# A change to a kernel

A Trainium2 kernel in Tile for eight cores. Each change is traced through the code before it is run; then its result is given, and at the end why.

## The inputs

From the reference program:

~~~python
kernel_name = 'mk_recurrent_d1_jaxref_r8_281d79'
~~~

The reference program's inputs, by name, type and shape, before any split over the cores:

~~~text
L0_attn_x: bfloat16 [16, 256, 128]
L0_attn_Wq: bfloat16 [128, 128]
L0_attn_Aq: bfloat16 [128, 8]
L0_attn_Bq: bfloat16 [8, 128]
L0_attn_Wk: bfloat16 [128, 128]
L0_attn_Ak: bfloat16 [128, 8]
L0_attn_Bk: bfloat16 [8, 128]
L0_attn_Wv: bfloat16 [128, 128]
L0_attn_Av: bfloat16 [128, 8]
L0_attn_Bv: bfloat16 [8, 128]
L0_attn_Wp: bfloat16 [128, 128]
L0_ffn_W1: bfloat16 [8, 128, 512]
L0_ffn_b1: bfloat16 [8, 512]
L0_ffn_W2: bfloat16 [8, 512, 128]
L0_ffn_b2: bfloat16 [8, 128]
L0_ffn_Wr: bfloat16 [128, 8]
L0_ffn_br: bfloat16 [8]
~~~

## The kernel

This version passes the check below.

~~~python
import numpy as np
import ml_dtypes
import concourse.bass as bass
import concourse.tile as tile
from concourse import mybir
from concourse.libnrt import PhysicalAddress, get_dma_mask_from_physical, logical_to_physical_core_id
BF = mybir.dt.bfloat16
F16 = mybir.dt.float16
F32 = mybir.dt.float32
ACTF = mybir.ActivationFunctionType
OP = mybir.AluOpType
AX = mybir.AxisListType
NEG = -1.0e30
MROW = 11
MSC = 64.0
def input_shard_spec():
    return {"L0_attn_x": (("core_a", "core_b", "hbm"), None, None)}
def _bc(ap, axis, n):
    shape = list(ap.shape)
    shape[axis] = n
    return ap.broadcast_to(shape)
def _consts():
    ident = np.eye(128)
    mask = np.where(np.arange(128)[None, :] > np.arange(128)[:, None], NEG, 0.0)
    psel = np.zeros((128, 512))
    for g in range(4):
        for r in range(4):
            for d in range(8):
                psel[(4 * g + r) * 8 + d, g * 128 + 32 * r + d] = 1.0
    jt = np.zeros((128, 256))
    for p in range(128):
        if p % 32 in (8, 9, 10):
            jt[p] = np.arange(256)
        if p % 32 == MROW:
            jt[p] = MSC
    start = 2.0 ** (-(2.0 ** (-(4 - 3))))
    slopes = [np.float32(start * start**i) for i in range(16)]
    al = np.zeros((128, 4), np.float32)
    for g in range(4):
        for r in range(4):
            s = np.float32(slopes[4 * g + r])
            for k in range(3):
                part = np.float32(s.astype(ml_dtypes.bfloat16))
                al[32 * r + 8 + k, g] = -part
                s = np.float32(s - part)
    rank = np.tile(8.0 - np.arange(8), (128, 1))
    return np.concatenate([ident, mask, mask, mask.T, mask.T, psel, jt, al, rank], axis=1).astype(ml_dtypes.bfloat16)
def kernel(tc, ins, outs):
    nc = tc.nc
    x_d = ins["L0_attn_x"]
    out = outs[0]
    cb_np = _consts()
    cb_d = nc.inline_tensor(cb_np, name="cb")
    NCB = cb_np.shape[1]
    with (
        tc.sbuf_pool(name="s", bufs=1) as s,
        tc.sbuf_pool(name="w", bufs=2) as w,
        tc.psum_pool(name="pa", bufs=2) as pa,
        tc.psum_pool(name="pf", bufs=2) as pf,
        tc.psum_pool(name="py", bufs=1) as py,
        tc.psum_pool(name="pm", bufs=1) as pm,
    ):
        x = s.tile([128, 2, 2, 128], BF, name="x")
        nc.sync.dma_start(out=x[:], in_=x_d[:, :, :].rearrange("b (p c) d -> p b c d", c=2))
        cb = s.tile([128, NCB], BF, name="cb")
        nc.scalar.dma_start(out=cb[:], in_=cb_d[:, :])
        la = s.tile([128, 3, 32], BF, name="la")
        nc.vector.memset(la[:], 0.0)
        wqkv = s.tile([128, 3, 128], BF, name="wqkv")
        wp = s.tile([128, 128], BF, name="wp")
        lb = s.tile([128, 128], BF, name="lb")
        aeng = [nc.sync, nc.scalar, nc.gpsimd]
        beng = [nc.sync, nc.scalar, nc.gpsimd]
        for i, n in enumerate("qkv"):
            aeng[i].dma_start(out=la[:, i, 0:8], in_=ins["L0_attn_A" + n][:, :])
            beng[i].dma_start(out=lb[32 * i : 32 * i + 8, :], in_=ins["L0_attn_B" + n][:, :])
            (nc.sync, nc.scalar, nc.sync)[i].dma_start(out=wqkv[:, i], in_=ins["L0_attn_W" + n][:, :])
        wr = s.tile([128, 8], BF, name="wr")
        nc.gpsimd.dma_start(out=wr[:], in_=ins["L0_ffn_Wr"][:, :])
        br = s.tile([128, 8], BF, name="br")
        nc.gpsimd.dma_start(out=br[:], in_=_bc(ins["L0_ffn_br"][:].unsqueeze(0), 0, 128))
        b1 = s.tile([8, 512], BF, name="b1")
        nc.sync.dma_start(out=b1[:], in_=ins["L0_ffn_b1"][:, :])
        b2 = s.tile([8, 128], BF, name="b2")
        nc.scalar.dma_start(out=b2[:], in_=ins["L0_ffn_b2"][:, :])
        w1 = s.tile([128, 8, 512], BF, name="w1")
        w2 = s.tile([128, 8, 4, 128], BF, name="w2")
        for h in range(2):
            es = slice(4 * h, 4 * h + 4)
            nc.sync.dma_start(out=w1[:, es], in_=ins["L0_ffn_W1"][es].rearrange("e d h -> d e h"))
            nc.sync.dma_start(out=w2[:, es], in_=ins["L0_ffn_W2"][es].rearrange("e (p c) d -> p e c d", c=4))
        nc.sync.dma_start(out=wp[:], in_=ins["L0_attn_Wp"][:, :])
        ident = cb[:, 0:128]
        mask2 = cb[:, 128:384].rearrange("p (n c) -> p n c", c=128)
        maskT2 = cb[:, 384:640].rearrange("p (n c) -> p n c", c=128)
        psel = cb[:, 640:1152]
        jt = cb[:, 1152:1408]
        alb = cb[:, 1408:1412]
        rank = cb[:, 1412:1420]
        tiny = s.tile([128, 4], F32, name="tiny")
        mhalf = s.tile([128, 4], F32, name="mhalf")
        wz = s.tile([128, 512], BF, name="wz")
        nc.vector.memset(tiny[:], 1.0)
        nc.vector.memset(wz[:], 0.0)
        nc.gpsimd.memset(mhalf[:], -0.5)
        tiny2 = s.tile([128, 4], F32, name="tiny2")
        nc.gpsimd.tensor_tensor(tiny2[:], tiny[:], mhalf[:], OP.pow)
        tiny3 = s.tile([128, 4], F32, name="tiny3")
        nc.scalar.activation(tiny3[:], tiny[:], ACTF.Exp)
        pz = py.tile([128, 512], F32, name="pz", tag="y")
        for _ in range(8):
            nc.tensor.matmul(pz[:], wz[:, 0:128], wz[:], start=True, stop=True)
        al = s.tile([128, 4], F32, name="al")
        nc.vector.tensor_copy(al[:], alb)
        st = s.tile([128, 4, 6], F32, name="st")
        mv = s.tile([128, 4, 2], F32, name="mv")
        rstd = s.tile([128, 4], F32, name="rstd")
        xn = s.tile([128, 4, 128], F16, name="xn")
        xc = x[:].rearrange("p b c d -> p (b c) d")
        for c in range(4):
            nc.vector.bn_stats(st[:, c], xc[:, c])
        for c in range(4):
            nc.vector.bn_aggr(mv[:, c], st[:, c])
        ve = s.tile([128, 4], F32, name="ve")
        nc.vector.tensor_scalar(ve[:], mv[:, :, 1], 1e-5, None, OP.add)
        nc.gpsimd.tensor_tensor(rstd[:], ve[:], mhalf[:], OP.pow)
        for c in range(4):
            nc.vector.tensor_scalar(xn[:, c], xc[:, c], mv[:, c, 0:1], rstd[:, c : c + 1], OP.subtract, OP.mult)
        xT = s.tile([128, 4, 128], BF, name="xT")
        pt = pf.tile([128, 4, 128], BF, name="pt", tag="f")
        for c in range(4):
            nc.tensor.transpose(pt[:, c], xc[:, c], ident)
        nc.scalar.copy(xT[:], pt[:])
        aT = s.tile([96, 128], BF, name="aT")
        ps = pf.tile([96, 128], BF, name="paT", tag="f")
        nc.tensor.transpose(ps[:], la[:].rearrange("p n r -> p (n r)"), ident)
        nc.scalar.activation(aT[:], ps[:], ACTF.Copy, scale=2.0)
        pab = pa.tile([128, 2, 512], F32, name="pab", tag="a")
        pav = pm.tile([128, 128], F32, name="pav", tag="m")
        for i in range(3):
            dst = pab[:, i, 0:128] if i < 2 else pav[:]
            nc.tensor.matmul(dst, aT[32 * i : 32 * i + 8, :], lb[32 * i : 32 * i + 8, :], start=True, stop=True)
        we = s.tile([128, 3, 128], F16, name="we")
        nc.vector.tensor_tensor(we[:, 0:2], pab[:, :, 0:128], wqkv[:, 0:2], OP.add)
        nc.vector.tensor_tensor(we[:, 2], pav[:], wqkv[:, 2], OP.add)
        xnT = s.tile([128, 2, 256], F16, name="xnT")
        ptn = pm.tile([128, 2, 2, 128], F32, name="ptn", tag="m")
        for c in range(4):
            nc.tensor.matmul(ptn[:, c // 2, c % 2], xn[:, c], ident, start=True, stop=True)
        pw = pa.tile([128, 2, 512], F32, name="pw", tag="a")
        nc.tensor.matmul(pw[:, 0], we[:, 0], psel, start=True, stop=True)
        nc.tensor.matmul(pw[:, 1], we[:, 1], psel, start=True, stop=True)
        pwv = pf.tile([128, 128], F32, name="pwv", tag="f")
        nc.tensor.matmul(pwv[:], we[:, 2], ident, start=True, stop=True)
        wqT = s.tile([128, 512], F16, name="wqT")
        wkT = s.tile([128, 512], F16, name="wkT")
        wvT = s.tile([128, 128], F16, name="wvT")
        nc.scalar.activation(wqT[:], pw[:, 0], ACTF.Copy, scale=1.0 / np.sqrt(8.0))
        nc.scalar.copy(wkT[:], pw[:, 1])
        nc.scalar.copy(wvT[:], pwv[:])
        nc.scalar.copy(xnT[:, 0].rearrange("d (p c) -> d p c", c=2), ptn[:, 0].rearrange("d c p -> d p c"))
        nc.vector.tensor_copy(xnT[:, 1].rearrange("d (p c) -> d p c", c=2), ptn[:, 1].rearrange("d c p -> d p c"))
        xnT2 = xnT[:].rearrange("d b t -> d (b t)")
        qT, kT = [], []
        for g in range(4):
            ps = pa.tile([128, 2, 512], F32, name="pqk", tag="a")
            nc.tensor.matmul(ps[:, 0], wqT[:, g * 128 : g * 128 + 128], xnT2, start=True, stop=True)
            nc.tensor.matmul(ps[:, 1], wkT[:, g * 128 : g * 128 + 128], xnT2, start=True, stop=True)
            qg = s.tile([128, 2, 256], F16, name=f"qT{g}")
            nc.scalar.activation(qg[:].rearrange("p b t -> p (b t)"), ps[:, 0], ACTF.Identity, bias=al[:, g : g + 1])
            kg = s.tile([128, 2, 256], F16, name=f"kT{g}")
            nc.vector.tensor_tensor(
                kg[:], ps[:, 1].rearrange("p (b t) -> p b t", b=2), _bc(jt.unsqueeze(1), 1, 2), OP.add
            )
            qT.append(qg)
            kT.append(kg)
        ones = s.tile([128, 128], BF, name="ones")
        nc.gpsimd.memset(ones[:], 1.0)
        nm = [s.tile([128, 2, 4, 32], BF, name=f"nm{b}") for b in range(2)]
        mT = [s.tile([128, 2, 128], F16, name=f"mT{i}") for i in range(4)]
        for b in range(2):
            nc.gpsimd.memset(nm[b][:], 0.0)
        prl = pm.tile([128, 5, 8], F32, name="prl", tag="m")
        for c in range(4):
            nc.tensor.matmul(prl[:, c], xT[:, c], wr[:], start=True, stop=True)
        nc.tensor.matmul(prl[:, 4], ones[:], wr[:], start=True, stop=True)
        lg = s.tile([128, 5, 8], F32, name="lg")
        nc.vector.tensor_copy(lg[:], prl[:])
        lgc = s.tile([128, 4, 8], F32, name="lgc")
        nc.vector.tensor_tensor(lgc[:], _bc(mv[:, :, 0:1], 2, 8), _bc(lg[:, 4:5], 1, 4), OP.mult)
        nc.vector.tensor_tensor(lgc[:], lg[:, 0:4], lgc[:], OP.subtract)
        nc.vector.tensor_tensor(lgc[:], lgc[:], _bc(rstd[:].unsqueeze(2), 2, 8), OP.mult)
        nc.vector.tensor_tensor(lgc[:], lgc[:], _bc(br[:].unsqueeze(1), 1, 4), OP.add)
        lmx = s.tile([128, 4], F32, name="lmx")
        nc.vector.tensor_reduce(lmx[:], lgc[:], axis=AX.X, op=OP.max)
        eqm = s.tile([128, 4, 8], F32, name="eqm")
        nc.vector.tensor_tensor(eqm[:], lgc[:], _bc(lmx[:].unsqueeze(2), 2, 8), OP.is_equal)
        nc.vector.tensor_tensor(eqm[:], eqm[:], _bc(rank.unsqueeze(1), 1, 4), OP.mult)
        idx = s.tile([128, 4], BF, name="idx")
        nc.vector.tensor_reduce(idx[:], eqm[:], axis=AX.X, op=OP.max)
        pidx = pm.tile([128, 2, 2, 128], F32, name="pidx", tag="m")
        for c in range(4):
            nc.tensor.matmul(
                pidx[:, c // 2, c % 2], _bc(idx[:, c : c + 1], 1, 128), ident, start=True, stop=True
            )
        idxb = s.tile([128, 2, 256], BF, name="idxb")
        for b in range(2):
            nc.scalar.copy(idxb[:, b].rearrange("d (p c) -> d p c", c=2), pidx[:, b].rearrange("d c p -> d p c"))
        b1T = s.tile([128, 4, 8], F32, name="b1T")
        xm = s.tile([128, 8, 512], BF, name="xm")
        idxb2 = idxb[:].rearrange("d b t -> d (b t)")
        def ffn_bias():
            ps = pf.tile([128, 4, 8], F32, name="pb1", tag="f")
            b1v = b1[:].rearrange("e (p c) -> e p c", c=4)
            for c in range(4):
                nc.tensor.matmul(ps[:, c], b1v[:, :, c], ident[0:8, 0:8], start=True, stop=True)
            nc.scalar.copy(b1T[:], ps[:])
        def ffn_mask(e):
            mk = w.tile([128, 512], BF, name="mk")
            nc.vector.tensor_scalar(mk[:], idxb2, float(8 - e), None, OP.is_equal)
            nc.gpsimd.tensor_tensor(xm[:, e], mk[:], xnT2, OP.mult)
        v1 = s.tile([128, 4, 16, 9], F16, name="v1")
        nc.gpsimd.memset(v1[:], 1.0)
        def vproj():
            ps = pm.tile([128, 4, 128], F32, name="pv", tag="m")
            for c in range(4):
                nc.tensor.matmul(ps[:, c], xnT2[:, c * 128 : c * 128 + 128], wvT[:], start=True, stop=True)
            nc.scalar.copy(v1[:, :, :, 0:8], ps[:].rearrange("p c (h d) -> p c h d", d=8))
        wpT = s.tile([128, 128], BF, name="wpT")
        def wp_prep():
            ps = pf.tile([128, 128], BF, name="pwp", tag="f")
            nc.tensor.transpose(ps[:], wp[:], ident)
            nc.scalar.activation(wpT[:], ps[:], ACTF.Copy, scale=0.5)
        yT = py.tile([128, 512], F32, name="yT", tag="y")
        hq = []
        def ffn_up(n):
            e, c = divmod(n, 4)
            w1v = w1[:, e].rearrange("d (p c) -> d p c", c=4)
            ps = pf.tile([128, 512], F32, name="ph", tag="f")
            nc.tensor.matmul(ps[:], w1v[:, :, c], xm[:, e], start=True, stop=True)
            h = w.tile([128, 512], BF, name="h", bufs=4)
            if n % 5 < 3:
                nc.scalar.activation(h[:], ps[:], ACTF.Relu, bias=b1T[:, c, e : e + 1])
            else:
                nc.vector.tensor_scalar(h[:], ps[:], b1T[:, c, e : e + 1], 0.0, OP.add, OP.max)
            hq.append((e, c, h))
        def ffn_down():
            e, c, h = hq.pop(0)
            nc.tensor.matmul(yT[:], w2[:, e, c], h[:], start=(e == 0 and c == 0), stop=False)
            if e == 7 and c == 3:
                ob = _bc(ones[0:8, 0:1], 1, 512)
                nc.tensor.matmul(yT[:], b2[:], ob, start=False, stop=True)
        mx = [s.tile([128, 4, 4, 3], F32, name=f"mx{b}") for b in range(2)]
        def rows(n):
            b, g, rr = n // 8, (n // 2) % 4, n % 2
            return b, g, rr
        def pass1(n):
            b, g, rr = rows(n)
            S = pa.tile([128, 2, 512], F32, name="S", tag="a")
            for k in range(2):
                r = 2 * rr + k
                q = qT[g][32 * r : 32 * r + MROW, b]
                kk = kT[g][32 * r : 32 * r + MROW, b]
                nc.tensor.matmul(S[:, k, 0:128], q[:, 0:128], kk[:, 0:128], start=True, stop=False, skip_group_check=True)
                nc.tensor.matmul(S[:, k, 128:384], q[:, 128:256], kk[:, 0:256], start=False, stop=False, skip_group_check=True)
            for k in range(2):
                dg = S[:, k].rearrange("p (n c) -> p n c", c=128)[:, 0:4:2][:, 0:2]
                nc.tensor.matmul(dg, ident, mask2, start=False, stop=True, skip_group_check=True)
            nc.vector.tensor_reduce(
                mx[b][:, g, 2 * rr : 2 * rr + 2, :],
                S[:, :, 0:384].rearrange("p k (n c) -> p k n c", c=128),
                axis=AX.X,
                op=OP.max,
            )
        def fold(b, hf):
            i = 2 * b + hf
            gs = slice(2 * hf, 2 * hf + 2)
            nmv = nm[b][:, :, :, gs].rearrange("p q r g -> p q g r")
            nc.vector.tensor_copy(nmv[:, 0], mx[b][:, gs, :, 0])
            nc.vector.tensor_tensor(nmv[:, 1], mx[b][:, gs, :, 1], mx[b][:, gs, :, 2], OP.max)
            ps = pf.tile([128, 2, 128], BF, name="pmT", tag="f")
            for q in range(2):
                nc.tensor.transpose(ps[:, q], nm[b][:, q].rearrange("p r i -> p (r i)"), ident)
            nc.scalar.activation(mT[i][:], ps[:], ACTF.Copy, scale=-1.0 / MSC)
            for g in range(2 * hf, 2 * hf + 2):
                nc.sync.dma_start(
                    out=qT[g][MROW : MROW + 97 : 32, b], in_=mT[i][g : g + 97 : 32].rearrange("p q t -> p (q t)")
                )
        o = s.tile([128, 2, 2, 128], BF, name="o")
        oT = s.tile([128, 2, 256], BF, name="oT")
        pend = {}
        po = {}
        def pass2(n):
            b, g, rr = rows(n)
            S = pa.tile([128, 2, 512], F32, name="S", tag="a")
            for k in range(2):
                r = 2 * rr + k
                q = qT[g][32 * r : 32 * r + MROW + 1, b]
                kk = kT[g][32 * r : 32 * r + MROW + 1, b]
                nc.tensor.matmul(S[:, k, 0:256], kk[:, 0:128], q[:, 0:256], start=True, stop=False, skip_group_check=True)
                nc.tensor.matmul(S[:, k, 256:384], kk[:, 128:256], q[:, 128:256], start=False, stop=False, skip_group_check=True)
            for k in range(2):
                dg = S[:, k].rearrange("p (n c) -> p n c", c=128)[:, 0:4:2][:, 0:2]
                nc.tensor.matmul(dg, ident, maskT2, start=False, stop=True, skip_group_check=True)
            P = w.tile([128, 2, 384], F16, name="P", bufs=3)
            nc.scalar.activation(P[:], S[:, :, 0:384], ACTF.Exp)
            pend[n] = P
        def pv(n):
            b, g, rr = rows(n)
            P = pend.pop(n)
            if n % 8 == 0:
                po[b] = pm.tile([128, 2, 16, 9], F32, name="po", tag="m")
            p = po[b]
            for k in range(2):
                hh = 4 * g + 2 * rr + k
                nc.tensor.matmul(p[:, 0, hh], P[:, k, 0:128], v1[:, 2 * b, hh], start=True, stop=True, skip_group_check=True)
                nc.tensor.matmul(p[:, 1, hh], P[:, k, 128:256], v1[:, 2 * b, hh], start=True, stop=False, skip_group_check=True)
                nc.tensor.matmul(p[:, 1, hh], P[:, k, 256:384], v1[:, 2 * b + 1, hh], start=False, stop=True, skip_group_check=True)
        def norm(b):
            p = po[b]
            rc = w.tile([128, 2, 16], F32, name="rc")
            nc.vector.reciprocal(rc[:], p[:, :, :, 8])
            nc.vector.tensor_tensor(
                o[:, b].rearrange("p q (h d) -> p q h d", d=8), p[:, :, :, 0:8], _bc(rc[:].unsqueeze(3), 3, 8), OP.mult
            )
            pt = pf.tile([128, 2, 128], BF, name="poT", tag="f")
            for qb in range(2):
                nc.tensor.transpose(pt[:, qb], o[:, b, qb], ident)
            nc.vector.tensor_copy(oT[:, b], pt[:].rearrange("d q t -> d (q t)"))
        th = s.tile([128, 512], F32, name="th")
        gT = s.tile([128, 2, 256], BF, name="gT")
        gt = s.tile([128, 2, 2, 128], BF, name="gt")
        def gate():
            nc.scalar.activation(th[:], yT[:], ACTF.Tanh, scale=0.5)
            nc.vector.scalar_tensor_tensor(gT[:].rearrange("d b t -> d (b t)"), th[:], 1.0, yT[:], OP.add, OP.mult)
            pt = pf.tile([128, 2, 2, 128], BF, name="pgt", tag="f")
            for b in range(2):
                gv = gT[:, b].rearrange("d (p c) -> d p c", c=2)
                for c in range(2):
                    nc.tensor.transpose(pt[:, b, c], gv[:, :, c], ident)
            nc.vector.tensor_copy(gt[:], pt[:])
        res = s.tile([128, 2, 2, 128], BF, name="res")
        orow = out[:, :, :].rearrange("b (p c) d -> p b (c d)", c=2)
        def final(b):
            ps = pf.tile([128, 2, 128], F32, name="pao", tag="f")
            ov = oT[:, b].rearrange("d (p c) -> d p c", c=2)
            for c in range(2):
                nc.tensor.matmul(ps[:, c], ov[:, :, c], wpT[:], start=True, stop=True)
            t = w.tile([128, 2, 128], F32, name="t")
            nc.vector.tensor_tensor(t[:], ps[:], gt[:, b], OP.mult)
            nc.vector.tensor_tensor(res[:, b], t[:], x[:, b], OP.add)
        every = s.tile([128, 7, 2, 256], BF, name="every")
        SK = 6
        nf = 0
        ffn_bias()
        for e in range(8):
            ffn_mask(e)
        for i in range(16 + SK + 1):
            if i < 16:
                pass1(i)
            if SK <= i < 16 + SK:
                pass2(i - SK)
            if i == 0:
                vproj()
            for _ in range(2):
                if nf < 32 and i >= 1:
                    ffn_up(nf)
                    nf += 1
                    if len(hq) > 2:
                        ffn_down()
            if nf == 32:
                while hq:
                    ffn_down()
            if i - SK - 1 >= 0:
                pv(i - SK - 1)
            if i < 16 and i % 4 == 3:
                fold(i // 8, (i // 4) % 2)
            if i == 2:
                wp_prep()
            if i == 3:
                nc.gpsimd.memset(every[:], 0.0)
            if i == SK + 8:
                norm(0)
            if i == 18:
                gate()
                final(0)
        norm(1)
        final(1)
        groups = [list(range(8))]
        with tc.collective(replica_groups=groups, shared_outs=[every[:]], sems=2) as cc:
            for b in range(2):
                for arm in tc.SwitchCoreId([mybir.EngineType.Pool], n=256):
                    base = arm.logical - arm.logical % 8
                    rank_ = arm.logical % 8
                    phys0 = logical_to_physical_core_id(base, arm.node_id_4) % 128
                    if rank_ == 0:
                        inc = 0
                        for r in range(1, 8):
                            ph = logical_to_physical_core_id(base + r, arm.node_id_4) % 128
                            inc += bin(get_dma_mask_from_physical(ph, phys0)).count("1")
                        cc.wait_entry_barrier(synchronizes=[every[:]])
                        cc.wait_inc(cc.sems[b], inc, acquire=[every[:]])
                    else:
                        me = int(arm) % 128
                        pa0 = PhysicalAddress.from_phys(phys0)
                        cc.remote_dma(
                            every[:, rank_ - 1, b],
                            res[:, b].rearrange("p c d -> p (c d)"),
                            remote_sem=cc.sems[b],
                            pid=pa0.pnc,
                            routing_id=pa0.rid,
                            dma_engine_mask=get_dma_mask_from_physical(me, phys0),
                        )
        nc.sync.dma_start(out=orow[:, 0:2], in_=res[:].rearrange("p b c d -> p b (c d)"))
        ev = every[:].rearrange("p r b f -> p (r b) f")
        nc.sync.dma_start(out=orow[:, 2:9], in_=ev[:, 0:7])
        nc.scalar.dma_start(out=orow[:, 9:16], in_=ev[:, 7:14])
~~~

## The check

Each version is built for the chip and then run in the instruction-level simulator with its race detector on. The run must end, and the outputs must be finite and agree with the reference within bounds. A version can fail by a data race, a semaphore race, a deadlock, NaN or inf, wrong values, a read of memory that it has not written, or a refusal by the build. The simulator fills memory that was never written with NaN and refuses most reads of bytes that still belong to an earlier tile. Tile gives a tile its slot at its first write; tiles of one tag take their slots in the order in which the code first writes them, while other ready work may be reordered; a deadlock over slots is found when the kernel is built. The race detector takes semaphore waits and drains, with what follows from them, as order. Queue order serves between TensorE's matmuls and transposes, except in the row-tile case below; on another engine it does not order a compute instruction's write after an earlier compute instruction's read, whatever the distance. It also counts as data races, when nothing orders them, two engines on one PSUM bank and 32-partition quadrant, reads included; two matmuls from different row tiles of one tiling mode into one bank and quadrant; and two Pool instructions in which different Q7 cores both read or both write the same 16 partitions, the cores being counted from each operand's start partition. A wait on an engine's compute instruction covers its earlier compute instructions. Most reads of SBUF or PSUM bytes last written under another tensor's name are refused, padding included.

## Change 1, to the kernel above

~~~diff
--- before.py
+++ after.py
@@ -22,11 +22,6 @@
 def _consts():
     ident = np.eye(128)
     mask = np.where(np.arange(128)[None, :] > np.arange(128)[:, None], NEG, 0.0)
-    psel = np.zeros((128, 512))
-    for g in range(4):
-        for r in range(4):
-            for d in range(8):
-                psel[(4 * g + r) * 8 + d, g * 128 + 32 * r + d] = 1.0
     jt = np.zeros((128, 256))
     for p in range(128):
         if p % 32 in (8, 9, 10):
@@ -44,14 +39,17 @@
                 al[32 * r + 8 + k, g] = -part
                 s = np.float32(s - part)
     rank = np.tile(8.0 - np.arange(8), (128, 1))
-    return np.concatenate([ident, mask, mask, mask.T, mask.T, psel, jt, al, rank], axis=1).astype(ml_dtypes.bfloat16)
+    return (
+        np.concatenate([ident, al, rank], axis=1).astype(ml_dtypes.bfloat16),
+        np.concatenate([jt, mask, mask.T], axis=1).astype(ml_dtypes.bfloat16),
+    )
 def kernel(tc, ins, outs):
     nc = tc.nc
     x_d = ins["L0_attn_x"]
     out = outs[0]
-    cb_np = _consts()
+    ca_np, cb_np = _consts()
+    ca_d = nc.inline_tensor(ca_np, name="ca")
     cb_d = nc.inline_tensor(cb_np, name="cb")
-    NCB = cb_np.shape[1]
     with (
         tc.sbuf_pool(name="s", bufs=1) as s,
         tc.sbuf_pool(name="w", bufs=2) as w,
@@ -61,57 +59,60 @@
         tc.psum_pool(name="pm", bufs=1) as pm,
     ):
         x = s.tile([128, 2, 2, 128], BF, name="x")
-        nc.sync.dma_start(out=x[:], in_=x_d[:, :, :].rearrange("b (p c) d -> p b c d", c=2))
-        cb = s.tile([128, NCB], BF, name="cb")
-        nc.scalar.dma_start(out=cb[:], in_=cb_d[:, :])
+        ca = s.tile([128, 140], BF, name="ca")
+        cb = s.tile([128, 512], BF, name="cb")
         la = s.tile([128, 3, 32], BF, name="la")
-        nc.vector.memset(la[:], 0.0)
+        lb = s.tile([128, 128], BF, name="lb")
         wqkv = s.tile([128, 3, 128], BF, name="wqkv")
         wp = s.tile([128, 128], BF, name="wp")
-        lb = s.tile([128, 128], BF, name="lb")
-        aeng = [nc.sync, nc.scalar, nc.gpsimd]
-        beng = [nc.sync, nc.scalar, nc.gpsimd]
-        for i, n in enumerate("qkv"):
-            aeng[i].dma_start(out=la[:, i, 0:8], in_=ins["L0_attn_A" + n][:, :])
-            beng[i].dma_start(out=lb[32 * i : 32 * i + 8, :], in_=ins["L0_attn_B" + n][:, :])
-            (nc.sync, nc.scalar, nc.sync)[i].dma_start(out=wqkv[:, i], in_=ins["L0_attn_W" + n][:, :])
         wr = s.tile([128, 8], BF, name="wr")
-        nc.gpsimd.dma_start(out=wr[:], in_=ins["L0_ffn_Wr"][:, :])
         br = s.tile([128, 8], BF, name="br")
-        nc.gpsimd.dma_start(out=br[:], in_=_bc(ins["L0_ffn_br"][:].unsqueeze(0), 0, 128))
         b1 = s.tile([8, 512], BF, name="b1")
-        nc.sync.dma_start(out=b1[:], in_=ins["L0_ffn_b1"][:, :])
         b2 = s.tile([8, 128], BF, name="b2")
-        nc.scalar.dma_start(out=b2[:], in_=ins["L0_ffn_b2"][:, :])
         w1 = s.tile([128, 8, 512], BF, name="w1")
         w2 = s.tile([128, 8, 4, 128], BF, name="w2")
+        nc.vector.memset(la[:], 0.0)
+        nc.sync.dma_start(out=x[:], in_=x_d[:, :, :].rearrange("b (p c) d -> p b c d", c=2))
+        nc.scalar.dma_start(out=ca[:], in_=ca_d[:, :])
+        for i, n in enumerate("qkv"):
+            nc.gpsimd.dma_start(out=la[:, i, 0:8], in_=ins["L0_attn_A" + n][:, :])
+            (nc.scalar, nc.scalar, nc.gpsimd)[i].dma_start(out=lb[32 * i : 32 * i + 8, :], in_=ins["L0_attn_B" + n][:, :])
+            nc.sync.dma_start(out=wqkv[:, i], in_=ins["L0_attn_W" + n][:, :])
+        nc.sync.dma_start(out=wr[:], in_=ins["L0_ffn_Wr"][:, :])
+        nc.sync.dma_start(out=cb[:], in_=cb_d[:, :])
+        nc.gpsimd.dma_start(out=br[:], in_=_bc(ins["L0_ffn_br"][:].unsqueeze(0), 0, 128))
+        nc.sync.dma_start(out=b1[:], in_=ins["L0_ffn_b1"][:, :])
         for h in range(2):
             es = slice(4 * h, 4 * h + 4)
             nc.sync.dma_start(out=w1[:, es], in_=ins["L0_ffn_W1"][es].rearrange("e d h -> d e h"))
             nc.sync.dma_start(out=w2[:, es], in_=ins["L0_ffn_W2"][es].rearrange("e (p c) d -> p e c d", c=4))
+        nc.sync.dma_start(out=b2[:], in_=ins["L0_ffn_b2"][:, :])
         nc.sync.dma_start(out=wp[:], in_=ins["L0_attn_Wp"][:, :])
-        ident = cb[:, 0:128]
-        mask2 = cb[:, 128:384].rearrange("p (n c) -> p n c", c=128)
-        maskT2 = cb[:, 384:640].rearrange("p (n c) -> p n c", c=128)
-        psel = cb[:, 640:1152]
-        jt = cb[:, 1152:1408]
-        alb = cb[:, 1408:1412]
-        rank = cb[:, 1412:1420]
+        ident = ca[:, 0:128]
+        alb = ca[:, 128:132]
+        rank = ca[:, 132:140]
+        jt = cb[:, 0:256]
+        mask2 = _bc(cb[:, 256:384].unsqueeze(1), 1, 2)
+        maskT2 = _bc(cb[:, 384:512].unsqueeze(1), 1, 2)
         tiny = s.tile([128, 4], F32, name="tiny")
         mhalf = s.tile([128, 4], F32, name="mhalf")
         wz = s.tile([128, 512], BF, name="wz")
         nc.vector.memset(tiny[:], 1.0)
         nc.vector.memset(wz[:], 0.0)
+        tiny3 = s.tile([128, 4], F32, name="tiny3")
+        nc.scalar.activation(tiny3[:], tiny[:], ACTF.Exp)
         nc.gpsimd.memset(mhalf[:], -0.5)
+        psel = s.tile([128, 16, 32], BF, name="psel")
+        nc.gpsimd.memset(psel[:], 0.0)
+        ones = s.tile([128, 128], BF, name="ones")
+        nc.gpsimd.memset(ones[:], 1.0)
         tiny2 = s.tile([128, 4], F32, name="tiny2")
         nc.gpsimd.tensor_tensor(tiny2[:], tiny[:], mhalf[:], OP.pow)
-        tiny3 = s.tile([128, 4], F32, name="tiny3")
-        nc.scalar.activation(tiny3[:], tiny[:], ACTF.Exp)
+        nc.gpsimd.tensor_copy(psel[:, :, 0:8], ident.rearrange("p (h d) -> p h d", d=8))
+        psel = psel[:].rearrange("p h d -> p (h d)")
         pz = py.tile([128, 512], F32, name="pz", tag="y")
-        for _ in range(8):
+        for _ in range(10):
             nc.tensor.matmul(pz[:], wz[:, 0:128], wz[:], start=True, stop=True)
-        al = s.tile([128, 4], F32, name="al")
-        nc.vector.tensor_copy(al[:], alb)
         st = s.tile([128, 4, 6], F32, name="st")
         mv = s.tile([128, 4, 2], F32, name="mv")
         rstd = s.tile([128, 4], F32, name="rstd")
@@ -124,8 +125,15 @@
         ve = s.tile([128, 4], F32, name="ve")
         nc.vector.tensor_scalar(ve[:], mv[:, :, 1], 1e-5, None, OP.add)
         nc.gpsimd.tensor_tensor(rstd[:], ve[:], mhalf[:], OP.pow)
-        for c in range(4):
+        nmr = s.tile([128, 2], F32, name="nmr")
+        nc.vector.scalar_tensor_tensor(nmr[:], mv[:, 2:4, 0], -1.0, rstd[:, 2:4], OP.mult, OP.mult)
+        for c in range(2):
             nc.vector.tensor_scalar(xn[:, c], xc[:, c], mv[:, c, 0:1], rstd[:, c : c + 1], OP.subtract, OP.mult)
+            nc.scalar.activation(
+                xn[:, c + 2], xc[:, c + 2], ACTF.Identity, bias=nmr[:, c : c + 1], scale=rstd[:, c + 2 : c + 3]
+            )
+        al = s.tile([128, 4], F32, name="al")
+        nc.vector.tensor_copy(al[:], alb)
         xT = s.tile([128, 4, 128], BF, name="xT")
         pt = pf.tile([128, 4, 128], BF, name="pt", tag="f")
         for c in range(4):
@@ -174,28 +182,26 @@
             )
             qT.append(qg)
             kT.append(kg)
-        ones = s.tile([128, 128], BF, name="ones")
-        nc.gpsimd.memset(ones[:], 1.0)
-        nm = [s.tile([128, 2, 4, 32], BF, name=f"nm{b}") for b in range(2)]
-        mT = [s.tile([128, 2, 128], F16, name=f"mT{i}") for i in range(4)]
-        for b in range(2):
-            nc.gpsimd.memset(nm[b][:], 0.0)
+        nm = [s.tile([128, 4, 32], BF, name=f"nm{i}") for i in range(2)]
+        mT = [s.tile([128, 128], F16, name=f"mT{i}") for i in range(8)]
+        for i in range(2):
+            nc.gpsimd.memset(nm[i][:], 0.0)
         prl = pm.tile([128, 5, 8], F32, name="prl", tag="m")
         for c in range(4):
             nc.tensor.matmul(prl[:, c], xT[:, c], wr[:], start=True, stop=True)
         nc.tensor.matmul(prl[:, 4], ones[:], wr[:], start=True, stop=True)
         lg = s.tile([128, 5, 8], F32, name="lg")
-        nc.vector.tensor_copy(lg[:], prl[:])
+        nc.scalar.copy(lg[:], prl[:])
         lgc = s.tile([128, 4, 8], F32, name="lgc")
-        nc.vector.tensor_tensor(lgc[:], _bc(mv[:, :, 0:1], 2, 8), _bc(lg[:, 4:5], 1, 4), OP.mult)
-        nc.vector.tensor_tensor(lgc[:], lg[:, 0:4], lgc[:], OP.subtract)
-        nc.vector.tensor_tensor(lgc[:], lgc[:], _bc(rstd[:].unsqueeze(2), 2, 8), OP.mult)
-        nc.vector.tensor_tensor(lgc[:], lgc[:], _bc(br[:].unsqueeze(1), 1, 4), OP.add)
+        nc.gpsimd.tensor_tensor(lgc[:], _bc(mv[:, :, 0:1], 2, 8), _bc(lg[:, 4:5], 1, 4), OP.mult)
+        nc.gpsimd.tensor_tensor(lgc[:], lg[:, 0:4], lgc[:], OP.subtract)
+        nc.gpsimd.tensor_tensor(lgc[:], lgc[:], _bc(rstd[:].unsqueeze(2), 2, 8), OP.mult)
+        nc.gpsimd.tensor_tensor(lgc[:], lgc[:], _bc(br[:].unsqueeze(1), 1, 4), OP.add)
         lmx = s.tile([128, 4], F32, name="lmx")
         nc.vector.tensor_reduce(lmx[:], lgc[:], axis=AX.X, op=OP.max)
         eqm = s.tile([128, 4, 8], F32, name="eqm")
-        nc.vector.tensor_tensor(eqm[:], lgc[:], _bc(lmx[:].unsqueeze(2), 2, 8), OP.is_equal)
-        nc.vector.tensor_tensor(eqm[:], eqm[:], _bc(rank.unsqueeze(1), 1, 4), OP.mult)
+        nc.gpsimd.tensor_tensor(eqm[:], lgc[:], _bc(lmx[:].unsqueeze(2), 2, 8), OP.is_equal)
+        nc.gpsimd.tensor_tensor(eqm[:], eqm[:], _bc(rank.unsqueeze(1), 1, 4), OP.mult)
         idx = s.tile([128, 4], BF, name="idx")
         nc.vector.tensor_reduce(idx[:], eqm[:], axis=AX.X, op=OP.max)
         pidx = pm.tile([128, 2, 2, 128], F32, name="pidx", tag="m")
@@ -254,7 +260,7 @@
         def rows(n):
             b, g, rr = n // 8, (n // 2) % 4, n % 2
             return b, g, rr
-        def pass1(n):
+        def s1(n):
             b, g, rr = rows(n)
             S = pa.tile([128, 2, 512], F32, name="S", tag="a")
             for k in range(2):
@@ -263,34 +269,37 @@
                 kk = kT[g][32 * r : 32 * r + MROW, b]
                 nc.tensor.matmul(S[:, k, 0:128], q[:, 0:128], kk[:, 0:128], start=True, stop=False, skip_group_check=True)
                 nc.tensor.matmul(S[:, k, 128:384], q[:, 128:256], kk[:, 0:256], start=False, stop=False, skip_group_check=True)
+            return S
+        def diag(S, m):
             for k in range(2):
-                dg = S[:, k].rearrange("p (n c) -> p n c", c=128)[:, 0:4:2][:, 0:2]
-                nc.tensor.matmul(dg, ident, mask2, start=False, stop=True, skip_group_check=True)
+                dg = S[:, k].rearrange("p (n c) -> p n c", c=128)[:, 0:4:2]
+                nc.tensor.matmul(dg, ident, m, start=False, stop=True, skip_group_check=True)
+        def rowmax(n, S):
+            b, g, rr = rows(n)
+            diag(S, mask2)
             nc.vector.tensor_reduce(
                 mx[b][:, g, 2 * rr : 2 * rr + 2, :],
                 S[:, :, 0:384].rearrange("p k (n c) -> p k n c", c=128),
                 axis=AX.X,
                 op=OP.max,
             )
-        def fold(b, hf):
-            i = 2 * b + hf
-            gs = slice(2 * hf, 2 * hf + 2)
-            nmv = nm[b][:, :, :, gs].rearrange("p q r g -> p q g r")
-            nc.vector.tensor_copy(nmv[:, 0], mx[b][:, gs, :, 0])
-            nc.vector.tensor_tensor(nmv[:, 1], mx[b][:, gs, :, 1], mx[b][:, gs, :, 2], OP.max)
-            ps = pf.tile([128, 2, 128], BF, name="pmT", tag="f")
+        def fold(b, g):
+            i = 4 * b + g
+            t = nm[i % 2]
+            nc.vector.tensor_copy(t[:, :, 0], mx[b][:, g, :, 0])
+            nc.vector.tensor_tensor(t[:, :, 1], mx[b][:, g, :, 1], mx[b][:, g, :, 2], OP.max)
+            ps = pf.tile([128, 128], BF, name="pmT", tag="f")
+            nc.tensor.transpose(ps[:], t[:].rearrange("p r i -> p (r i)"), ident)
+            nc.scalar.activation(mT[i][:], ps[:], ACTF.Copy, scale=-1.0 / MSC)
             for q in range(2):
-                nc.tensor.transpose(ps[:, q], nm[b][:, q].rearrange("p r i -> p (r i)"), ident)
-            nc.scalar.activation(mT[i][:], ps[:], ACTF.Copy, scale=-1.0 / MSC)
-            for g in range(2 * hf, 2 * hf + 2):
                 nc.sync.dma_start(
-                    out=qT[g][MROW : MROW + 97 : 32, b], in_=mT[i][g : g + 97 : 32].rearrange("p q t -> p (q t)")
+                    out=qT[g][MROW : MROW + 97 : 32, b, 128 * q : 128 * q + 128], in_=mT[i][q : q + 97 : 32, :]
                 )
         o = s.tile([128, 2, 2, 128], BF, name="o")
         oT = s.tile([128, 2, 256], BF, name="oT")
         pend = {}
         po = {}
-        def pass2(n):
+        def s2(n):
             b, g, rr = rows(n)
             S = pa.tile([128, 2, 512], F32, name="S", tag="a")
             for k in range(2):
@@ -299,9 +308,9 @@
                 kk = kT[g][32 * r : 32 * r + MROW + 1, b]
                 nc.tensor.matmul(S[:, k, 0:256], kk[:, 0:128], q[:, 0:256], start=True, stop=False, skip_group_check=True)
                 nc.tensor.matmul(S[:, k, 256:384], kk[:, 128:256], q[:, 128:256], start=False, stop=False, skip_group_check=True)
-            for k in range(2):
-                dg = S[:, k].rearrange("p (n c) -> p n c", c=128)[:, 0:4:2][:, 0:2]
-                nc.tensor.matmul(dg, ident, maskT2, start=False, stop=True, skip_group_check=True)
+            return S
+        def probs(n, S):
+            diag(S, maskT2)
             P = w.tile([128, 2, 384], F16, name="P", bufs=3)
             nc.scalar.activation(P[:], S[:, :, 0:384], ACTF.Exp)
             pend[n] = P
@@ -340,7 +349,6 @@
                     nc.tensor.transpose(pt[:, b, c], gv[:, :, c], ident)
             nc.vector.tensor_copy(gt[:], pt[:])
         res = s.tile([128, 2, 2, 128], BF, name="res")
-        orow = out[:, :, :].rearrange("b (p c) d -> p b (c d)", c=2)
         def final(b):
             ps = pf.tile([128, 2, 128], F32, name="pao", tag="f")
             ov = oT[:, b].rearrange("d (p c) -> d p c", c=2)
@@ -349,69 +357,87 @@
             t = w.tile([128, 2, 128], F32, name="t")
             nc.vector.tensor_tensor(t[:], ps[:], gt[:, b], OP.mult)
             nc.vector.tensor_tensor(res[:, b], t[:], x[:, b], OP.add)
-        every = s.tile([128, 7, 2, 256], BF, name="every")
-        SK = 6
-        nf = 0
+        every = [s.tile([128, 7, 256], BF, name=f"every{b}") for b in range(2)]
+        def send(cc, b):
+            for arm in tc.SwitchCoreId([mybir.EngineType.Pool], n=256):
+                base = arm.logical - arm.logical % 8
+                rank_ = arm.logical % 8
+                phys0 = logical_to_physical_core_id(base, arm.node_id_4) % 128
+                if rank_ == 0:
+                    inc = 0
+                    for r in range(1, 8):
+                        ph = logical_to_physical_core_id(base + r, arm.node_id_4) % 128
+                        inc += bin(get_dma_mask_from_physical(ph, phys0)).count("1")
+                    if b == 0:
+                        cc.wait_entry_barrier(synchronizes=[e[:] for e in every])
+                    cc.wait_inc(cc.sems[b], inc, acquire=[every[b][:]])
+                else:
+                    me = int(arm) % 128
+                    pa0 = PhysicalAddress.from_phys(phys0)
+                    cc.remote_dma(
+                        every[b][:, rank_ - 1],
+                        res[:, b].rearrange("p c d -> p (c d)"),
+                        remote_sem=cc.sems[b],
+                        pid=pa0.pnc,
+                        routing_id=pa0.rid,
+                        dma_engine_mask=get_dma_mask_from_physical(me, phys0),
+                    )
+        SK = 5
+        N = 16
+        st_ = {"f": 0}
         ffn_bias()
         for e in range(8):
             ffn_mask(e)
-        for i in range(16 + SK + 1):
-            if i < 16:
-                pass1(i)
-            if SK <= i < 16 + SK:
-                pass2(i - SK)
-            if i == 0:
-                vproj()
-            for _ in range(2):
-                if nf < 32 and i >= 1:
-                    ffn_up(nf)
-                    nf += 1
-                    if len(hq) > 2:
-                        ffn_down()
-            if nf == 32:
-                while hq:
-                    ffn_down()
-            if i - SK - 1 >= 0:
-                pv(i - SK - 1)
-            if i < 16 and i % 4 == 3:
-                fold(i // 8, (i // 4) % 2)
-            if i == 2:
-                wp_prep()
-            if i == 3:
-                nc.gpsimd.memset(every[:], 0.0)
-            if i == SK + 8:
-                norm(0)
-            if i == 18:
-                gate()
-                final(0)
-        norm(1)
-        final(1)
-        groups = [list(range(8))]
-        with tc.collective(replica_groups=groups, shared_outs=[every[:]], sems=2) as cc:
+        def up(k):
+            for _ in range(k):
+                if st_["f"] < 32:
+                    ffn_up(st_["f"])
+                    st_["f"] += 1
+        def down(keep):
+            while len(hq) > keep:
+                ffn_down()
+        for b in range(2):
+            nc.gpsimd.memset(every[b][:], 0.0)
+        with tc.collective(replica_groups=[list(range(8))], shared_outs=[e[:] for e in every], sems=2) as cc:
+            with tc.manual_schedule(engines={mybir.EngineType.PE}):
+                for i in range(N + SK + 1):
+                    j = i - SK
+                    Sa = s1(i) if i < N else None
+                    Sb = s2(j) if 0 <= j < N else None
+                    if Sa is not None:
+                        rowmax(i, Sa)
+                    if Sb is not None:
+                        probs(j, Sb)
+                    if i == 0:
+                        vproj()
+                    if i >= 1:
+                        up(1)
+                        down(2)
+                        up(1)
+                    if j - 1 >= 0:
+                        pv(j - 1)
+                        if j - 1 == 7:
+                            norm(0)
+                    down(2)
+                    if 1 <= i < SK:
+                        up(1)
+                        down(2)
+                    if st_["f"] == 32:
+                        down(0)
+                    if i < N and i % 2 == 1:
+                        fold(i // 8, (i // 2) % 4)
+                    if i == 2:
+                        wp_prep()
+                    if i == 15:
+                        gate()
+                        final(0)
+                norm(1)
+                final(1)
             for b in range(2):
-                for arm in tc.SwitchCoreId([mybir.EngineType.Pool], n=256):
-                    base = arm.logical - arm.logical % 8
-                    rank_ = arm.logical % 8
-                    phys0 = logical_to_physical_core_id(base, arm.node_id_4) % 128
-                    if rank_ == 0:
-                        inc = 0
-                        for r in range(1, 8):
-                            ph = logical_to_physical_core_id(base + r, arm.node_id_4) % 128
-                            inc += bin(get_dma_mask_from_physical(ph, phys0)).count("1")
-                        cc.wait_entry_barrier(synchronizes=[every[:]])
-                        cc.wait_inc(cc.sems[b], inc, acquire=[every[:]])
-                    else:
-                        me = int(arm) % 128
-                        pa0 = PhysicalAddress.from_phys(phys0)
-                        cc.remote_dma(
-                            every[:, rank_ - 1, b],
-                            res[:, b].rearrange("p c d -> p (c d)"),
-                            remote_sem=cc.sems[b],
-                            pid=pa0.pnc,
-                            routing_id=pa0.rid,
-                            dma_engine_mask=get_dma_mask_from_physical(me, phys0),
-                        )
-        nc.sync.dma_start(out=orow[:, 0:2], in_=res[:].rearrange("p b c d -> p b (c d)"))
-        ev = every[:].rearrange("p r b f -> p (r b) f")
-        nc.sync.dma_start(out=orow[:, 2:9], in_=ev[:, 0:7])
-        nc.scalar.dma_start(out=orow[:, 9:16], in_=ev[:, 7:14])
+                send(cc, b)
+        orow = out[:, :, :].rearrange("b (p c) d -> p b (c d)", c=2)
+        nc.sync.dma_start(out=orow[:, 0:1], in_=res[:, 0:1].rearrange("p b c d -> p b (c d)"))
+        nc.sync.dma_start(out=orow[:, 2:16:2], in_=every[0][:])
+        nc.scalar.dma_start(out=orow[:, 1:2], in_=res[:, 1:2].rearrange("p b c d -> p b (c d)"))
+        nc.scalar.dma_start(out=orow[:, 3:9:2], in_=every[1][:, 0:3])
+        nc.sync.dma_start(out=orow[:, 9:16:2], in_=every[1][:, 3:7])
~~~

### Trace

1. The diff, hunk by hunk.
 - `_consts` drops the host `psel` and returns two arrays: `ca` = ident, al, rank; `cb` = jt, mask, mask.T.
 - The loads are regrouped over sync, scalar and gpsimd queues, and `mask2`/`maskT2` become step-0 broadcasts.
 - `psel` becomes a `[128,16,32]` tile built on Pool; `ones` moves earlier; there are ten warm-up matmuls.
 - `xn` chunks 2 and 3 are now computed on ScalarE through `nmr`.
 - `nm` becomes two `[128,4,32]` tiles, and `mT` becomes eight `[128,128]` tiles.
 - The router copy moves to ScalarE, and its elementwise ops move to Pool.
 - `pass1`/`pass2` split into `s1`/`rowmax` and `s2`/`probs` (tag "a"); `fold` now runs per `(b, g)`.
 - `every` splits in two. The main loop runs with `SK = 5`, inside `tc.collective` and with a manual PE order. On rank 0, `send` meets the entry barrier only at `b == 0`. There are five output DMAs.

2. Constant columns. `ca` is 128+4+8 = 140 columns, as in `ca = s.tile([128, 140]`. Its slices 0:128, 128:132 and 132:140 follow the concatenation order. `cb` is 256+128+128 = 512 columns, and jt, mask and mask.T lie at 0, 256 and 384. `_bc(cb[:, 256:384].unsqueeze(1), 1, 2)` has shape [128,2,128]. It is a moving operand whose partitions come from dim 0, and it matches `dg`: 512/128 = 4 blocks, of which `0:4:2` gives blocks 0 and 2. These are the two diagonal blocks of both score layouts.

3. `psel`. The old entry was row (4g+r)*8+d, column 128g+32r+d. With h = 4g+r the copy puts `ident[p, 8h+d]` at column 32h+d, which is the same matrix. `nc.gpsimd.memset(psel[:], 0.0)` covers the other 24 columns of each group, so nothing unwritten is read. Could the two Pool writes collide across Q7 cores? Both start at partition 0, so core k serves the same 16 partitions in each, and Tile tracks the overlap. The operands are SBUF only, as Pool requires.

4. Loads. The `la` memset precedes the three DMAs into `la[:, i, 0:8]`, and the tile dependency orders them. `lb` is read only at rows 32i..32i+7, each written by its own DMA. No load casts its dtype, so any queue may carry it. `b2`, `wp`, `br` and `wr` are each loaded before their readers in the code.

5. Normalisation. `nmr` = mean * -1 * rstd for chunks 2 and 3. ScalarE then gives x*rstd + nmr, which equals (x-mean)*rstd. The Trainium skill's ScalarE page gives out = func(scale*in+bias) with per-partition pointer operands allowed for both. Indices: `nmr[:, c]` pairs with `rstd[:, c+2]` and `xn[:, c+2]` for c = 0, 1. All four chunks are written.

6. Router. `nc.scalar.copy(lg[:], prl[:])` takes the PSUM read. The Pool ops then read `mv`, `lg`, `rstd`, `br`, `lmx` and `rank`, all in SBUF at partition 0. The reductions stay on VectorE. In-place `lgc` uses equal patterns, and the arithmetic is unchanged. Whether Pool accepts `is_equal` is a small open point; the Trainium skill does not say.

7. `fold`. For i = 4b+g the tile is `nm[i % 2]`. Column 32r holds the first query block's maximum and column 32r+1 the second's. After the transpose, row 32r+q holds head r, block q. The DMA reads rows q, q+32, q+64, q+96 and writes rows 11, 43, 75, 107 at columns 128q..128q+127. Both sides are [4,128]. With -1/64 in `mT` and 64 in `jt`, the product is the negative maximum, as before. Reusing `nm[0]` at i = 2 overwrites columns 0 and 1 only, after the transpose that read them; Tile tracks that write after read.

8. Is row 11 ready for `s2`? `fold(0,0)` comes at trip 1, after `rowmax(0)` and `rowmax(1)`; `s2(0)` comes at trip 5. The last fold (b=1, g=3) is at trip 15, and `s2(14)` is at trip 19. Every `s2` follows its fold in the code and waits for the DMA. `s1` reads only rows up to 32r+10.

9. Tag "a", two slots, with PE in code order. At trip 5, `s1(5)` takes one slot and `s2(0)` the other. Then `diag` and the reduce free Sa, and `diag` and Exp free Sb. No third S is written before those readers, so could `s1(6)` block them? It comes later on PE than both `diag` calls, so no cycle arises. `P` has three slots: `probs(j)` comes before `pv(j-1)`, so at most two are live.

10. Accumulation flags inside one S. `start=True` clears the bank's bits, the second product overwrites its clear columns, and `diag` adds. The `s2` matmuls now placed between target another slot's banks. k = 0 and 1 are different row tiles in different banks. `diag` uses all 128 rows, so it is not another row tile of the same 32-row mode. No zero region or row-tile conflict is added.

11. FFN counts. Trips 1 to 4 issue three `up` each: 12. Trips 5 to 14 issue two each: 20, for a total of 32 at trip 14. `down(0)` there empties `hq`, including the closing `b2` matmul. `gate()` at trip 15 therefore reads a finished `yT`. Before each `up`, `hq` holds at most two, so at most three `h` tiles are pending against four slots. At trip 1 the lengths run 1, 2, 3 and then 2 after `down(2)`.

12. Tag "m", one slot: `pidx`, `pv` at trip 0, `po[0]` from trip 6. `pv(7)` happens when j = 8, at trip 13, and `norm(0)` follows at once. `po[1]` is first written by `pv(8)` at trip 14, after all of `po[0]`'s readers in the code. `final(0)` at trip 15 has `oT[:,0]` (trip 13), `wpT` (trip 2) and `gt` (just made). `pv(15)` is at trip 21, the last of `range(22)`, and then comes `norm(1)`. Tag "f" tiles are each evacuated by ScalarE or VectorE with no later PE work needed first. PSUM stays at 4+2+1+1 = 8 banks.

13. Collective. Both `every[b]` are memset in the code before `tc.collective` opens, and both are in `shared_outs`. Does rank 0 lack the barrier for b = 1? The b = 0 arm runs first on the same Pool stream, and its barrier names `synchronizes=[e[:] for e in every]`, both tensors. `sems[0]` and `sems[1]` each have seven senders, and `inc` sums the same masks that the senders use. Each `wait_inc` acquires the tensor that its semaphore covers. Placing compute inside the scope adds no increments on these semaphores. The internals of the collective and of `manual_schedule` are not printed, and some risk stays there.

14. Could rank 0's Pool wait starve the rest? Senders depend on their own `res` and on the collective's entry barrier, whose opening follows the memsets. Rank 0's wait depends on no later Pool work of its own. That closes without a cycle.

15. Output rows. The old layout was row 2+2r+b. `2:16:2` takes the seven of b = 0; `3:9:2` takes three and `9:16:2` takes four of b = 1. Rows 0 and 1 come from `res`. All 16 are covered once. Other ranks read memset zeros, not unwritten bytes.

16. SBUF: the 1420-column constant tile shrinks to 140+512 columns, `psel` adds 1 KiB, and the fold tiles stay near their size. Growth is negligible.

17. No step leads to a failure. The riskiest new access is the remote write to `every[1]`, with only one `cc.wait_entry_barrier` call on rank 0; both `every` tensors are in `shared_outs` and are memset before the collective opens. What remains is unseen builder behaviour: Pool `is_equal`, and the manual order nested inside the collective. The forecast is a pass.

Verdict before the run: it passes the check (chance of passing: 77 in 100).

### Result

The version was refused by the build.

~~~text
AssertionError: tensor_tensor on nc.gpsimd: is_equal with in0 dt.float32, in1 dt.float32 and out dt.float32 has no Pool-engine datapath: with a floating-point out the Pool engine runs only pow, or add, subtract and mult on floating-point inputs (neuron-cc: NCC_IBIR766 "the Pool engine only supports pow/add/subtract/mult for float TensorTensor", or NCC_IXCG966 / NCC_IXCG083 when in0 is a 32- or 64-bit integer); use nc.vector.tensor_tensor
~~~

## Trying a fix

The message refuses `is_equal` in a `tensor_tensor` on `nc.gpsimd` with in0, in1 and out all float32: with a floating-point out, Pool runs only pow, add, subtract and mult. Step 6 left this open without deciding it. The one such line writes `eqm` from `lgc` and the broadcast `lmx`, three F32 tiles; the change moved it from `nc.vector` to `nc.gpsimd` together with five arithmetic ops. The repair has to run this comparison on an engine that has it, so this line alone returns to VectorE, as in the passing kernel. The four `lgc` ops and the `rank` product are mult, subtract or add on floats and stay on Pool. The other printed `is_equal`, in `ffn_mask`, is already on `nc.vector`.

~~~diff
--- before.py
+++ after.py
@@ -201,5 +201,5 @@
         nc.vector.tensor_reduce(lmx[:], lgc[:], axis=AX.X, op=OP.max)
         eqm = s.tile([128, 4, 8], F32, name="eqm")
-        nc.gpsimd.tensor_tensor(eqm[:], lgc[:], _bc(lmx[:].unsqueeze(2), 2, 8), OP.is_equal)
+        nc.vector.tensor_tensor(eqm[:], lgc[:], _bc(lmx[:].unsqueeze(2), 2, 8), OP.is_equal)
         nc.gpsimd.tensor_tensor(eqm[:], eqm[:], _bc(rank.unsqueeze(1), 1, 4), OP.mult)
         idx = s.tile([128, 4], BF, name="idx")
~~~

VectorE ran this same comparison in the passing kernel, and Tile orders it after the Pool writes of `lgc` and before the Pool product that rewrites `eqm`. No tile or byte is added. The refusal came early in the build, so it may hide a fault in the loop's manual PE order, in the slots of tags "a" and "f", or in rank 0's single barrier wait for both `every` tensors. The counts and orders recomputed from the code close, so a pass is more likely. Chance of passing: 76 in 100.

The patched version passed the check.

The run confirms that the comparison belongs on VectorE and that no other fault stops the check; the patched version was not run on a chip. The patch cures the fault for the check by using the engine that the message recommends. It gives up one part of the change, the move of that comparison to Pool, and Pool keeps the other five router operations. No other printed line needs mending.

## Why change 1 failed

The deciding rule comes from the build's message: which operations a Pool `tensor_tensor` may run depends on the operation together with the input and output dtypes, not on memory and partition alone. The Trainium skill's architecture overview places compare among VectorE's elementwise work. Before change 1 the `eqm` comparison stood on `nc.vector` with the same operands, and that protected it.

On a chip. The build refuses this version, so no program exists and nothing reaches a chip.

The trace in hindsight. Step 6 went wrong in its weighing. It wrote "the Pool ops then read `mv`, `lg`, `rstd`, `br`, `lmx` and `rank`, all in SBUF at partition 0" and "the arithmetic is unchanged". It thus tested memory and partition but did not settle the operations. It did raise the right question, "Whether Pool accepts `is_equal` is a small open point", and step 17 named it again as unseen builder behaviour, yet neither weighed it further. Step 17's "No step leads to a failure" and its forecast of a pass were therefore false.

The printed code gave reason to weigh it more. Every Pool `tensor_tensor` in the passing kernel uses `pow` or `mult`, and both its `is_equal` instructions, in `ffn_mask` and for `eqm`, sit on `nc.vector`. That pattern does not prove the rule, but this was the diff's only compare moved to Pool.

To carry over. When a change moves elementwise instructions to `nc.gpsimd`, check each op with its input and output dtypes: for a floating-point output the message allows `tensor_tensor` only `pow`, or `add`, `subtract` and `mult` on floating-point inputs, so a `tensor_tensor` `is_equal` with such an output stays on `nc.vector`.
